# A change to a kernel

A Trainium2 kernel in raw Bass. Each change is traced through the code before it is run; then its result is given, and at the end why.

## The inputs

From the reference program:

~~~python
kernel_name = 'mk_decoder_postln_d1_seqx_r2_098e56'
~~~

The reference program's inputs, by name, type and shape:

~~~text
x: float32 [4, 1024, 512]
ctx_1024: float32 [4, 1024, 512]
mask_BxSxS2_ik1: int32 [4, 1024, 1024]
L0_attn_Wa: float32 [512, 16]
L0_attn_ba: float32 [16]
L0_attn_We: float32 [512, 16]
L0_attn_be: float32 [16]
L0_attn_Wi: float32 [512, 512]
L0_attn_Wo: float32 [512, 512]
L0_attn_Wv: float32 [512, 512]
L0_attn_Wout: float32 [512, 512]
L0_attn_chi: float32 [16]
L0_attn_beta_p: float32 [16]
L0_attn_iv_p: float32 [16]
L0_attn_ov_p: float32 [16]
L0_xattn_Wq: float32 [512, 512]
L0_xattn_bq: float32 [512]
L0_xattn_Wk: float32 [512, 512]
L0_xattn_bk: float32 [512]
L0_xattn_Wv: float32 [512, 512]
L0_xattn_bv: float32 [512]
L0_xattn_Wo: float32 [512, 512]
L0_xattn_bo: float32 [512]
L0_ffn_sim_matrix: float32 [512, 16]
L0_ffn_gates: float32 [16]
L0_ffn_q_proj: float32 [16, 512, 64]
L0_ffn_k_proj: float32 [16, 512, 64]
L0_ffn_v_proj: float32 [16, 512, 64]
L0_ffn_o_proj: float32 [16, 64, 512]
~~~

## The kernel

This version passes the check below. Parts that the changes do not touch are left out, as marked.

~~~python
import math
from contextlib import ExitStack
import concourse.bass as bass
from concourse import mybir
P = 128
B, S, D, H = 4, 1024, 512, 16
DH = D // H
KT = D // P
TT = S // P
CH = 512
NC_ = S // CH
HALF = TT // NC_
PAIRS = H // 2
VW = DH + 2
EPS = 1e-5
SCALE = DH ** -0.5
MASKED = -57344.0 * 16384.0
ABSENT = -1e8
STACK_DMAS = 6
SLOTS = 3
PRING = 4
ALU = mybir.AluOpType
ACT = mybir.ActivationFunctionType
AX = mybir.AxisListType
# ... lines 25 to 29 left out
def attention_steps(masked):
    smax = lambda p: [("smax", p, h, t, c) for h in range(2) for t in range(TT) for c in range(NC_)]
    steps = [("Q", g, c) for g in range(KT) for c in range(NC_)]
# ... lines 33 to 40 left out
    for n, step in enumerate(rest):
# ... lines 42 to 49 left out
    GAPS = 4
# ... lines 51 to 93 left out
def attention(nc, masked, io):
    steps = attention_steps(masked)
    uses = [s for s in steps if s[0] not in ("st", "pv")]
    PER = len(uses) // 2
# ... lines 98 to 100 left out
    with ctx:
# ... lines 102 to 104 left out
        ctx.enter_context(nc.sbuf_tensor(f"arena{int(masked)}", [P, size], mybir.dt.uint8))
        start = -(-base // 64) * 64
        wide = {F32: 4, F32R: 4, BF16: 2, FP8: 1, I32: 4}
        def sb(name, shape, dt=F32, at=None):
            n = wide[dt]
            for k in shape[1:]:
                n *= k
            if at is None:
                at = start + used[0]
                used[0] += -(-n // 64) * 64
                assert used[0] + 64 <= size, (name, used[0], size)
            t = nc.alloc_sbuf_tensor_at(f"{name}_{int(masked)}", shape, dt, offset=at)
            place[name] = at
            return t
        place = {}
        sem = lambda n: ctx.enter_context(nc.semaphore(f"{n}_{int(masked)}"))
        stack = sb("stack", [P, SLOTS, 4, S], F32R)
        x_hi = stack[:, 1, :, :]
# ... lines 123 to 131 left out
        stage = sb("stage", [P, 2, S])
        u = sb("u", [P, NC_, CH])
        r = sb("r", [P, TT, 2])
        eye = sb("eye", [P, P])
# ... lines 136 to 141 left out
        mv = sb("mv", [P, TT, 2])
        sd = sb("sd", [P, TT])
        rstd = sb("rstd", [P, TT])
        tmp = sb("tmp", [P, TT])
# ... lines 146 to 155 left out
            ones = sb("ones", [P, 1])
# ... lines 157 to 172 left out
        psum = lambda n, shape: ctx.enter_context(nc.psum_tensor(f"{n}_{int(masked)}", shape, F32))
# ... lines 174 to 180 left out
        work_full = [sem(f"work_full{b}") for b in range(2)]
        work_free = [sem(f"work_free{b}") for b in range(2)]
        stage_full = [sem(f"stage_full{b}") for b in range(2)]
        stage_free = sem("stage_free")
        hi_split = sem("hi_split")
        chunk_ready = sem("chunk_ready")
        proj_done = sem("proj_done")
# ... lines 188 to 199 left out
        res_in = sem("res_in")
# ... lines 201 to 204 left out
        var_ready = sem("var_ready")
        sd_ready = sem("sd_ready")
        x_ready = sem("x_ready")
        stored = sem("stored")
# ... lines 209 to 229 left out
        NCH = len(chunks)
        upto = lambda what: max(n for n, c in enumerate(chunks) if c[0] == what) + 1
        def chunk_parts(what, k):
            if what in ("x", "x2"):
                return x_hi[:, k, :], x_lo[:, k, :]
            w = w1 if what in ("wq", "wv") else w0
            half = lambda part: w[:, part, 2 * k:2 * k + 2, :].rearrange("p k n -> p (k n)")
            return half(0), half(1)
        def wait_full(eng, i, step):
            n = use_no[step]
            eng.wait_ge(work_full[n % 2], i * PER + n // 2 + 1)
            return work[n % 2], work_free[n % 2]
        def alone(eng):
            eng.sem_inc(apart, 1)
        def chunks_of(what):
            return [n for n in range(NCH) if chunks[n][0] == what]
        SHARED = len([c for c in chunks if c[0] in shared])
        def nth_in_slot(n):
            return len([m for m in range(n + 1) if m % 2 == n % 2])
        def wait_place(eng, i, what):
            if what == "wq":
                eng.wait_ge(pv_done, 1 + i * PAIRS * TT)
            else:
                eng.wait_ge(proj_done, 1 + i * 4 + 1)
            eng.wait_ge(chunk_ready, i * NCH + chunks_of(what)[0])
# ... lines 255 to 317 left out
                def max_row(p):
                    sp.wait_ge(mrow_ready, i * PAIRS + p + 1)
                    alone(sp)
                    sp.dma_start(stack[3 * DH:3 * DH + 1, p % SLOTS, 0:2, :].bitcast(F32),
                                 mrow[:, :].bitcast(F32)).then_inc(mrow_in[p % SLOTS], 16)
# ... lines 323 to 343 left out
            def split(raw, hi, lo):
                pool.tensor_scalar(hi, raw, 1.0, 0.0, ALU.mult, ALU.add)
                pool.drain()
                return pool.tensor_tensor(lo, raw, hi.bitcast(F32), ALU.subtract)
# ... lines 348 to 439 left out
                def parts(out, hi_l, lo_l, hi_r, lo_r):
                    for k in range(KT):
                        for n, (a, b) in enumerate(((hi_l, hi_r), (hi_l, lo_r), (lo_l, hi_r))):
                            last = pe.matmul(out, a(k), b(k), start=(k == 0 and n == 0),
                                             stop=(k == KT - 1 and n == 2))
                    return last
                def smax_ready(p):
                    s = p % SLOTS
                    pe.wait_ge(stacked[s], (i * len(pair_slots[s]) + pair_slots[s].index(p) + 1) * STACK_DMAS * 16)
# ... lines 449 to 594 left out
                def split_hi(what):
                    wait_place(act, i, what)
                    alone(act)
                    for n in chunks_of(what):
                        act.wait_ge(stage_full[n % 2], (i * (NCH // 2) + nth_in_slot(n)) * 16)
                        act.activation(chunk_parts(*chunks[n])[0], stage[:, n % 2, :], ACT.Copy).then_inc(hi_split, 1)
                def load_mask_pieces(src, pieces):
                    for n in pieces:
                        t, c = n // NC_ % TT, n % NC_
                        act.wait_ge(mstage_free, 1 + i * 2 * NC_ * TT + max(n - 1, 0))
                        alone(act)
                        act.dma_start(mstage[:, n % 2, :],
                                      src[bass.ds(i, 1), t * P:(t + 1) * P, c * CH:(c + 1) * CH]
                                      .rearrange("b p s -> (b p) s")).then_inc(mstage_full[n % 2], 16)
# ... lines 609 to 691 left out
        def _(dve):
# ... lines 693 to 729 left out
            with dve.Fori(0, B) as i:
                def take_sums(p):
                    alone(dve)
                    dve.drain()
                    dve.wait_ge(pv_done, 1 + i * PAIRS * TT + (p + 1) * TT)
                    for c in range(NC_):
                        if masked:
                            dve.tensor_copy(u[:, c, :], acc[:, c, :]).then_inc(u_ready, 1)
                        else:
                            dve.wait_ge(apx_ready, (i * PAIRS + p) * NC_ + c + 1)
                            dve.tensor_tensor(u[:, c, :], acc[:, c, :], apx[:, c, :], ALU.mult).then_inc(u_ready, 1)
                def split_lo(what):
                    wait_place(dve, i, what)
                    alone(dve)
                    for j, n in enumerate(chunks_of(what)):
                        hi, lo = chunk_parts(*chunks[n])
                        dve.wait_ge(hi_split, i * SHARED + (len(chunks_of("wq")) if what == "x2" else 0) + j + 1)
                        alone(dve)
                        dve.tensor_tensor(lo, stage[:, n % 2, :], hi.bitcast(F32), ALU.subtract)\
                           .then_inc(stage_free, 1)
                        dve.drain().then_inc(chunk_ready, 1)
                def maxima(p):
                    if p > 0:
                        n = use_no[("mneg", p - 1)]
                        dve.wait_ge(work_full[n % 2], i * PER + n // 2 + 1)
                    alone(dve)
                    dve.drain()
                    m = mx[:, p % 2, :].rearrange("p (n c) -> p n c", c=NC_)
                    if masked:
                        dve.tensor_tensor(mm[:, :], m[:, :, 0], m[:, :, 1], ALU.max)
                        dve.drain()
                        if p == 0:
                            dve.tensor_scalar(none[:, :], mm[:, 0:TT], ABSENT, None, ALU.is_lt)
                            dve.drain()
                        dve.tensor_scalar(mm[:, :], mm[:, :], ABSENT, None, ALU.max).then_inc(mm_ready, 1)
                    else:
                        dve.tensor_tensor(mm[:, :], m[:, :, 0], m[:, :, 1], ALU.max).then_inc(mm_ready, 1)
                for step in steps:
                    kind = step[0]
# ... lines 769 to 786 left out
                    if kind == "V":
# ... lines 788 to 790 left out
                        if masked:
                            dve.tensor_tensor(v_ext[:, t, :, 0:DH], val,
                                              bv[:, :].rearrange("p (h d) -> p h d", h=H), ALU.add).then_inc(free, 1)
                        else:
                            dve.tensor_tensor(v_ext[:, t, :, 0:DH], val,
                                              gate[:, t, :].unsqueeze(2).to_broadcast([P, H, DH]),
                                              ALU.mult).then_inc(free, 1)
                    elif kind == "EX":
                        bank, free = wait_full(dve, i, step)
                        c = step[1]
                        z = gate_t[0:2 * H, c * CH:(c + 1) * CH]
                        dve.tensor_scalar(z, bank[0:2 * H, :], bsm[:, 0:1], -87.0, ALU.add, ALU.max).then_inc(free, 1)
                        dve.drain().then_inc(gate_sum, 1)
                        dve.wait_ge(gate_exp, i * NC_ + c + 1)
# ... lines 805 to 815 left out
                    elif kind == "smax":
# ... lines 817 to 824 left out
                        else:
                            dve.tensor_reduce(mx[:, p % 2, j:j + 1], bank[:, :], AX.X, ALU.max).then_inc(free, 1)
                        if (h, t, c) == (1, TT - 1, NC_ - 1):
                            maxima(p)
                    elif kind == "CS":
                        bank, free = wait_full(dve, i, step)
                        dve.tensor_scalar(vmean[:, :], bank[:, 0:KT], 1.0 / S, None, ALU.mult).then_inc(free, 1)
                        dve.drain()
                        wide_mean = vmean[:, :].unsqueeze(2).to_broadcast([P, KT, P])
# ... lines 834 to 847 left out
                    elif kind == "den":
                        bank, free = wait_full(dve, i, step)
                        dve.reciprocal(r[:, :, :].rearrange("p t h -> p (t h)"), bank[:, 0:2 * TT]).then_inc(free, 1)
                        dve.drain().then_inc(r_ready, 1)
                    elif kind == "bc":
# ... lines 853 to 862 left out
                    elif kind == "out":
                        t = step[1]
                        bank, free = wait_full(dve, i, step)
                        if t == 0:
                            dve.wait_ge(res_in, i * 16 + 16)
                        dve.tensor_tensor(y[:, t, :], bank[:, :], y[:, t, :], ALU.add).then_inc(free, 1)
                        dve.drain()
                        dve.bn_stats(stats[:, :], y[:, t, :])
# ... lines 871 to 873 left out
                        if t == HALF or t == TT - 1:
                            half = slice(c * HALF, (c + 1) * HALF)
                            dve.drain()
                            dve.tensor_scalar(tmp[:, half], mv[:, half, 1], EPS, None, ALU.add).then_inc(var_ready, 1)
                        if t in (HALF + 1, TT - 1):
                            dve.wait_ge(sd_ready, i * NC_ + c + 1)
                            half = slice(c * HALF, (c + 1) * HALF)
                            alone(dve)
# ... lines 882 to 891 left out
                        if t > HALF:
                            ready = range((t - HALF - 1) * 2, (t - HALF) * 2) if t < TT - 1 else range(HALF, TT)
                            for q in ready:
                                dve.tensor_scalar(y[:, q, :], y[:, q, :], mv[:, q, 0:1], rstd[:, q:q + 1],
                                                  ALU.subtract, ALU.mult).then_inc(x_ready, 1)
E = 16
HD = 64
WIDE = E * HD
FK = WIDE // P
RING = 4
INV = HD ** -0.5
XC = 256
def ffn_steps():
    steps = [("LG",)] + [("proj", w, t) for w in range(6) for t in range(TT)]
    steps += [("turn", n) for n in range(TT // 2)]
    halves = lambda qt: range(1 if qt < TT // 2 else 2)
    for n in range(TT + 2):
        if 2 <= n:
            steps += [("mixed_t", n - 2, g) for g in range(2)]
        if n < TT:
            steps += [("score", n, c) for c in halves(n)]
        if 1 <= n <= TT:
            steps += [("prob_t", n - 1, c) for c in halves(n - 1)]
        if 2 <= n:
            steps.append(("out", n - 2))
        if 1 <= n <= TT:
            steps.append(("pv", n - 1))
    while len(steps) % RING:
        steps.append(("pad", len(steps) % RING))
    return steps
def expert_layer(nc, io):
    steps = ffn_steps()
    PER = len(steps) // RING
    use_no = {s: n for n, s in enumerate(steps)}
    ctx = ExitStack()
    with ctx:
# ... lines 928 to 930 left out
        ctx.enter_context(nc.sbuf_tensor("arena_e", [P, size], mybir.dt.uint8))
        def sb(name, shape, dt=F32, at=None):
            n = 4
            for k in shape[1:]:
                n *= k
            if at is None:
                at = start + used[0]
                used[0] += -(-n // 64) * 64
                assert used[0] + 64 <= size, (name, used[0], size)
            place[name] = at
            return nc.alloc_sbuf_tensor_at(f"{name}_e", shape, dt, offset=at)
        place = {}
        sem = lambda n: ctx.enter_context(nc.semaphore(f"{n}_e"))
        w_in = sb("w_in", [P, 6, 2, KT, CH], F32R)
        w_out = sb("w_out", [P, 2, FK, D], F32R)
        x = sb("x", [P, 2, KT, S], F32R)
        prob = sb("prob", [P, 2, S], at=place["x"])
        prob_t = sb("prob_t", [P, TT, P], at=place["x"] + 8 * S)
        mixed = sb("mixed", [P, E, HD], at=place["x"] + 12 * S)
        mixed_t = sb("mixed_t", [P, 2, FK, P], F32R, at=place["x"] + 16 * S)
        y = sb("y", [P, TT, D])
        weighted = sb("weighted", [P, 2, CH])
        part = sb("part", [P, HD])
        qkv = sb("qkv", [P, 3, TT, HD])
        q_t = sb("q_t", [HD, S])
        k_t = sb("k_t", [HD, S])
        stage = sb("stage", [P, 2, XC])
        w_stage = sb("w_stage", [P, 2, CH])
        eye = sb("eye", [P, P])
        causal = sb("causal", [P, P])
        lower = sb("lower", [P, E, E])
        square = sb("square", [P, CH], at=place["weighted"])
        sim_raw = sb("sim_raw", [P, KT, E])
        sim_sq = sb("sim_sq", [P, KT, E])
        sim = sb("sim", [P, 2, KT, E], F32R)
        ones = sb("ones", [P, P])
# ... lines 967 to 972 left out
        small = sb("small", [P, 10, TT])
# ... lines 974 to 978 left out
        mv = sb("mv", [P, TT, 2])
        sd = sb("sd", [P, TT])
        rstd = sb("rstd", [P, TT])
        tmp = sb("tmp", [P, TT])
        bank_of = [ctx.enter_context(nc.psum_tensor(f"work{b}_e", [P, CH], F32)) for b in range(RING)]
# ... lines 984 to 987 left out
        work_full = [sem(f"work_full{b}") for b in range(RING)]
        work_free = [sem(f"work_free{b}") for b in range(RING)]
        stage_full = [sem(f"stage_full{b}") for b in range(2)]
        stage_free = sem("stage_free")
        w_hi = sem("w_hi")
        w_ready = sem("w_ready")
        x_over = sem("x_over")
        x_full = [sem(f"x_full{b}") for b in range(2)]
        x_free = sem("x_free")
        x_ready = sem("x_ready")
        proj_done = sem("proj_done")
        res_in = sem("res_in")
        squares = sem("squares")
        roots = sem("roots")
        lg_ready = sem("lg_ready")
        exp_ready = sem("exp_ready")
# ... lines 1004 to 1011 left out
        var_ready = sem("var_ready")
        sd_ready = sem("sd_ready")
        y_ready = sem("y_ready")
        stored = sem("stored")
        w_chunks = [(w, k) for w in range(6) for k in range(KT)] + [(6, k) for k in range(FK)]
        NW = len(w_chunks)
        NX = KT * S // XC
        halves = lambda qt: range(1 if qt < TT // 2 else 2)
        keys = lambda qt, c: min(CH, (qt + 1) * P - c * CH)
        scored = lambda qt: sum(len(halves(q)) for q in range(qt + 1))
        SC = scored(TT - 1)
        def wait_full(eng, i, step):
            n = use_no[step]
            eng.wait_ge(work_full[n % RING], i * PER + n // RING + 1)
            return bank_of[n % RING], work_free[n % RING]
        def alone(eng):
            eng.sem_inc(apart, 1)
        block = ctx.enter_context(nc.Block("experts"))
        @block.sync
        def _(sp):
            for t, src in ((eye, io["eye"]), (causal, io["causal"])):
                sp.dma_start(t[:, :], src).then_inc(const_in, 16)
            sp.dma_start(lower[:, :, :], io["lower"].partition_broadcast(P)).then_inc(const_in, 16)
            sp.dma_start(gates[:, :], io["gates"].partition_broadcast(P)).then_inc(const_in, 16)
            sp.dma_start(sim_raw[:, :, :], io["sim"].rearrange("(k p) e -> p k e", p=P)).then_inc(const_in, 16)
            def load_x(i):
                for n in range(NX):
                    k, c = n // (S // XC), n % (S // XC)
                    sp.wait_ge(x_free, 1 + i * NX + max(n - 1, 0))
                    alone(sp)
                    sp.dma_start(stage[:, n % 2, :], io["src_t"][bass.ds(i, 1), k * P:(k + 1) * P, c * XC:(c + 1) * XC]
                                 .rearrange("b p s -> (b p) s")).then_inc(x_full[n % 2], 16)
            for n, (w, k) in enumerate(w_chunks):
                if n >= 2:
                    sp.wait_ge(stage_free, n - 1)
                if w < 6:
                    src = io[("wq", "wk", "wv")[w // 2]][k * P:(k + 1) * P, (w % 2) * CH:(w % 2 + 1) * CH]
                else:
                    src = io["wo"][k * P:(k + 1) * P, :]
                sp.dma_start(w_stage[:, n % 2, :], src).then_inc(stage_full[n % 2], 16)
            sp.wait_ge(setup, 3)
            with sp.Fori(0, B) as i:
                sp.wait_ge(stored, 1 + i * 16)
                alone(sp)
                sp.dma_start(y[:, :, :], io["res"][bass.ds(i, 1), :, :].rearrange("b (t p) d -> p (b t) d", p=P))\
                  .then_inc(res_in, 16)
                load_x(i)
                sp.wait_ge(y_ready, i * TT + TT)
                alone(sp)
                sp.dma_start(io["out"][bass.ds(i, 1), :, :].rearrange("b (t p) d -> p (b t) d", p=P), y[:, :, :])\
                  .then_inc(stored, 16)
            sp.wait_ge(stored, 1 + B * 16)
        @block.gpsimd
        def _(pool):
            for count in (*work_free, x_over, x_free, stored):
                pool.sem_inc(count, 1)
            pool.drain().then_inc(setup, 1)
            pool.wait_ge(setup, 3)
            with pool.Fori(0, B) as i:
                pool.wait_ge(x_over, 1 + i)
                alone(pool)
                for n in range(NX):
                    k, c = n // (S // XC), n % (S // XC)
                    pool.wait_ge(x_full[n % 2], (i * (NX // 2) + n // 2 + 1) * 16)
                    alone(pool)
                    hi, lo = (x[:, part, k, c * XC:(c + 1) * XC] for part in range(2))
                    pool.tensor_scalar(hi, stage[:, n % 2, :], 1.0, 0.0, ALU.mult, ALU.add)
                    pool.drain()
                    pool.tensor_tensor(lo, stage[:, n % 2, :], hi.bitcast(F32), ALU.subtract).then_inc(x_free, 1)
                pool.drain().then_inc(x_ready, 1)
        @block.tensor
        def _(pe):
            pe.wait_ge(setup, 3)
# ... lines 1085 to 1089 left out
            with pe.Fori(0, B) as i:
                def parts(out, hi_l, lo_l, hi_r, lo_r, tiles=KT):
                    for k in range(tiles):
                        for n, (a, b) in enumerate(((hi_l, hi_r), (hi_l, lo_r), (lo_l, hi_r))):
                            last = pe.matmul(out, a(k), b(k), start=(k == 0 and n == 0),
                                             stop=(k == tiles - 1 and n == 2))
                    return last
                for n, step in enumerate(steps):
                    kind = step[0]
                    bank = bank_of[n % RING]
                    pe.wait_ge(work_free[n % RING], 1 + i * PER + n // RING)
                    if kind == "LG":
                        pe.wait_ge(x_ready, i + 1)
                        for t in range(TT):
                            last = parts(bank[:, t * E:(t + 1) * E], lambda k: x[:, 0, k, t * P:(t + 1) * P],
                                         lambda k: x[:, 1, k, t * P:(t + 1) * P],
                                         lambda k: sim[:, 0, k, :], lambda k: sim[:, 1, k, :])
                    elif kind == "proj":
                        _, w, t = step
                        if t == 0:
                            pe.wait_ge(w_ready, (w + 1) * KT)
                        last = parts(bank[:, :], lambda k: x[:, 0, k, t * P:(t + 1) * P],
                                     lambda k: x[:, 1, k, t * P:(t + 1) * P],
                                     lambda k: w_in[:, w, 0, k, :], lambda k: w_in[:, w, 1, k, :])
# ... lines 1114 to 1146 left out
                    elif kind == "out":
                        qt = step[1]
                        pe.wait_ge(lo_ready, (i * TT + qt + 1) * 2)
                        if qt == 0:
                            pe.wait_ge(w_ready, NW)
                        last = parts(bank[:, :], lambda k: mixed_t[:, 0, k, :], lambda k: mixed_t[:, 1, k, :],
                                     lambda k: w_out[:, 0, k, :], lambda k: w_out[:, 1, k, :], FK)
                    elif kind == "pad":
                        last = pe.matmul(bank[:, 0:P], ones[:, :], eye[:, :], start=True, stop=True)
                    last.then_inc(work_full[n % RING], 1)
                    if step == ("out", TT - 1):
                        pe.drain().then_inc(x_over, 1)
        @block.scalar
        def _(act):
# ... lines 1161 to 1163 left out
            act.activation(norm[:, 2, :], gates[:, :], ACT.Exp, scale=-1.0)
            act.drain().then_inc(norm_sem, 1)
            act.wait_ge(setup, 3)
            for n, (w, k) in enumerate(w_chunks):
                act.wait_ge(stage_full[n % 2], 16 * (n // 2 + 1))
                hi = w_in[:, w, 0, k, :] if w < 6 else w_out[:, 0, k, :]
                act.activation(hi, w_stage[:, n % 2, :], ACT.Copy).then_inc(w_hi, 1)
            with act.Fori(0, B) as i:
                for step in steps:
                    kind = step[0]
                    if kind == "LG":
                        act.wait_ge(res_in, i * 16 + 16)
                        for t in range(TT):
                            act.activation(square[:, :], y[:, t, :], ACT.Square, accum_out=small[:, 0, t:t + 1])
                            act.drain()
                        act.activation(small[:, 1, :], small[:, 0, :], ACT.Sqrt)
                        act.drain().then_inc(roots, 1)
                        act.wait_ge(lg_ready, i + 1)
                        act.activation(pick[:, :, :], pick[:, :, :], ACT.Exp)
                        act.drain().then_inc(exp_ready, 1)
                    elif kind == "turn":
# ... lines 1185 to 1199 left out
                    elif kind == "prob_t":
                        _, qt, c = step
                        bank, free = wait_full(act, i, step)
                        act.activation(prob_t[:, c * 4:c * 4 + keys(qt, c) // P, :].rearrange("p k n -> p (k n)"),
                                       bank[:, 0:keys(qt, c)], ACT.Copy).then_inc(free, 1)
                        if c == halves(qt)[-1]:
                            act.drain().then_inc(prob_t_ready, 1)
                    elif kind == "mixed_t":
                        _, qt, g = step
                        n = use_no[step]
                        act.wait_ge(work_full[n % RING], i * PER + n // RING + 1)
                        act.activation(mixed_t[:, 0, g * 4:g * 4 + 4, :].rearrange("p k n -> p (k n)"),
                                       bank_of[n % RING][:, :], ACT.Copy)
                        act.drain().then_inc(hi_ready, 1)
                    elif kind == "pad":
                        bank, free = wait_full(act, i, step)
                        alone(act)
                        act.drain().then_inc(free, 1)
                    if step == ("out", TT - 1):
                        act.wait_ge(var_ready, i + 1)
                        act.activation(sd[:, :], tmp[:, :], ACT.Sqrt).then_inc(sd_ready, 1)
        @block.vector
        def _(dve):
            dve.memset(ones[:, :], 1.0)
# ... lines 1224 to 1233 left out
            def better_root(out, sq, root, hold):
                dve.tensor_scalar(root, root, 1e-12, None, ALU.max)
                dve.drain()
                dve.reciprocal(hold, root)
                dve.drain()
                dve.tensor_tensor(hold, hold, sq, ALU.mult)
                dve.drain()
                dve.tensor_tensor(hold, hold, root, ALU.add)
                dve.drain()
                dve.tensor_scalar(out, hold, 0.5, 1e-12, ALU.mult, ALU.max)
                dve.drain()
# ... lines 1245 to 1253 left out
            dve.drain()
            dve.tensor_tensor(sim[:, 1, :, :], sim_sq[:, :, :], sim[:, 0, :, :].bitcast(F32), ALU.subtract)
            dve.drain().then_inc(norm_sem, 1)
            for n, (w, k) in enumerate(w_chunks):
                dve.wait_ge(w_hi, n + 1)
                hi, lo = (w_in[:, w, part_, k, :] if w < 6 else w_out[:, part_, k, :] for part_ in range(2))
                dve.tensor_tensor(lo, w_stage[:, n % 2, :], hi.bitcast(F32), ALU.subtract).then_inc(stage_free, 1)
                dve.drain().then_inc(w_ready, 1)
            with dve.Fori(0, B) as i:
                for step in steps:
                    kind = step[0]
                    if kind == "LG":
                        bank, free = wait_full(dve, i, step)
                        dve.wait_ge(roots, i + 1)
                        alone(dve)
# ... lines 1269 to 1323 left out
                    elif kind == "proj":
# ... lines 1325 to 1327 left out
                        dve.tensor_tensor(prod.rearrange("p (e d) -> p e d", d=HD),
                                          bank[:, :].rearrange("p (e d) -> p e d", d=HD),
                                          rw[:, t, (w % 2) * 8:(w % 2) * 8 + 8].unsqueeze(2)
                                          .to_broadcast([P, 8, HD]), ALU.mult).then_inc(free, 1)
                        dve.drain()
                        target = qkv[:, w // 2, t, :] if w % 2 == 0 else part[:, :]
# ... lines 1334 to 1375 left out
                    elif kind == "mixed_t":
# ... lines 1377 to 1380 left out
                        dve.tensor_tensor(dst(1), bank_of[n % RING][:, :], dst(0).bitcast(F32), ALU.subtract)\
                           .then_inc(work_free[n % RING], 1)
                        dve.drain().then_inc(lo_ready, 1)
                    elif kind == "out":
                        t = step[1]
                        bank, free = wait_full(dve, i, step)
                        dve.tensor_tensor(y[:, t, :], bank[:, :], y[:, t, :], ALU.add).then_inc(free, 1)
                        dve.drain()
                        dve.bn_stats(stats[:, :], y[:, t, :])
                        dve.drain()
                        dve.bn_aggr(mv[:, t, :], stats[:, :])
                        if t == TT - 1:
                            dve.drain()
                            dve.tensor_scalar(tmp[:, :], mv[:, :, 1], EPS, None, ALU.add).then_inc(var_ready, 1)
                            dve.wait_ge(sd_ready, i + 1)
                            dve.reciprocal(rstd[:, :], sd[:, :])
                            dve.drain()
                            dve.tensor_tensor(sd[:, :], rstd[:, :], rstd[:, :], ALU.mult)
                            dve.drain()
                            dve.tensor_tensor(sd[:, :], sd[:, :], tmp[:, :], ALU.mult)
                            dve.drain()
                            dve.tensor_scalar(sd[:, :], sd[:, :], -0.5, 1.5, ALU.mult, ALU.add)
                            dve.drain()
                            dve.tensor_tensor(rstd[:, :], rstd[:, :], sd[:, :], ALU.mult)
                            dve.drain()
                            for q in range(TT):
                                dve.tensor_scalar(y[:, q, :], y[:, q, :], mv[:, q, 0:1], rstd[:, q:q + 1],
                                                  ALU.subtract, ALU.mult).then_inc(y_ready, 1)
def constants():
    import numpy as np
    eye = np.eye(P, dtype=np.float32)
    sel = {}
    for masked in (False, True):
        m = np.zeros((P, 2), np.float32)
        for h in range(2):
            m[64 * h + DH, h] = 1.0
            m[64 * h + DH + (2 if masked else 1), h] = 1.0
        sel[masked] = m
    sign = np.where(np.arange(P) % DH < DH // 2, 1.0, -1.0).astype(np.float32).reshape(P, 1)
    ap = np.zeros((2 * H + 1, PAIRS, P), np.float32)
    for p in range(PAIRS):
        for h in range(2):
            ap[2 * p + h, p, 64 * h:64 * h + DH + 1] = 1.0
            ap[2 * H, p, 64 * h + DH + 1] = 1.0
    return {"eye": eye, "neg_eye": -eye, "sel_den1": sel[False], "sel_den2": sel[True], "sel_ap": ap, "sign": sign,
            "causal": np.where(np.arange(P)[None, :] > np.arange(P)[:, None], np.float32(-1e30), np.float32(0)),
            "lower": np.tril(np.ones((E, E), np.float32), -1)}
def turned(a, axes):
    import numpy as np
    return np.ascontiguousarray(np.transpose(a, axes))
def program(nc, ins, out):
    scratch = lambda name, shape: nc.dram_tensor(name, shape, F32).ap()
# ... lines 1433 to 1436 left out
        wv=ins["L0_attn_Wv"], wo=ins["L0_attn_Wout"], wo_swapped=ins["Wout_swapped"],
# ... lines 1438 to 1447 left out
        src_t=x2_t, res=x2, sim=ins["L0_ffn_sim_matrix"], gates=ins["L0_ffn_gates"], wq=ins["q_proj_t"],
        wk=ins["k_proj_t"], wv=ins["v_proj_t"], wo=ins["o_proj"], out=out, eye=ins["eye"],
        causal=ins["causal"], lower=ins["lower"]))
def kernel(**inputs):
# ... lines 1452 to 1471 left out
    ins = {name: nc.dram_tensor(name, a.shape, mybir.dt.from_np(a.dtype), kind="ExternalInput").ap()
           for name, a in arrays.items()}
    out = nc.dram_tensor("out", (B, S, D), F32, kind="ExternalOutput").ap()
# ... lines 1475 to 1478 left out
~~~

## The check

Each version is built for the chip and then run in the instruction-level simulator with its race detector on. The run must end, and the outputs must be finite and agree with the reference within bounds. A version can fail by a data race, a semaphore race, a deadlock, NaN or inf, wrong values, a read of memory that it has not written, or a refusal by the build. The simulator fills memory that was never written with NaN and refuses most reads of bytes that still belong to an earlier tile. The race detector takes semaphore waits and drains, with what follows from them, as order. Queue order serves between TensorE's matmuls and transposes, except in the row-tile case below; on another engine it does not order a compute instruction's write after an earlier compute instruction's read, whatever the distance. It also counts as data races, when nothing orders them, two engines on one PSUM bank and 32-partition quadrant, reads included; two matmuls from different row tiles of one tiling mode into one bank and quadrant; and two Pool instructions in which different Q7 cores both read or both write the same 16 partitions, the cores being counted from each operand's start partition. A wait on an engine's compute instruction covers its earlier compute instructions. Most reads of SBUF or PSUM bytes last written under another tensor's name are refused, padding included.

## Change 1, to the kernel above

~~~diff
--- before.py
+++ after.py
@@ -898,11 +898,10 @@
 HD = 64
 WIDE = E * HD
 FK = WIDE // P
-RING = 4
+RING = 8
 INV = HD ** -0.5
-XC = 256
 def ffn_steps():
-    steps = [("LG",)] + [("proj", w, t) for w in range(6) for t in range(TT)]
+    steps = [("SQ",), ("LT", 0), ("LT", 1), ("LG",)] + [("proj", w, t) for w in range(6) for t in range(TT)]
     steps += [("turn", n) for n in range(TT // 2)]
     halves = lambda qt: range(1 if qt < TT // 2 else 2)
     for n in range(TT + 2):
@@ -945,21 +944,21 @@
         w_out = sb("w_out", [P, 2, FK, D], F32R)
         x = sb("x", [P, 2, KT, S], F32R)
         prob = sb("prob", [P, 2, S], at=place["x"])
-        prob_t = sb("prob_t", [P, TT, P], at=place["x"] + 8 * S)
-        mixed = sb("mixed", [P, E, HD], at=place["x"] + 12 * S)
-        mixed_t = sb("mixed_t", [P, 2, FK, P], F32R, at=place["x"] + 16 * S)
+        mixed_t = sb("mixed_t", [P, 2, FK, P], F32R, at=place["x"] + 8 * S)
+        prob_t = sb("prob_t", [P, TT, P])
         y = sb("y", [P, TT, D])
+        w_stage = sb("w_stage", [P, 2, KT, CH], at=place["y"])
         weighted = sb("weighted", [P, 2, CH])
+        mixed = sb("mixed", [P, E, HD], at=place["weighted"])
+        lg_t = sb("lg_t", [E, S], at=place["weighted"])
         part = sb("part", [P, HD])
         qkv = sb("qkv", [P, 3, TT, HD])
         q_t = sb("q_t", [HD, S])
         k_t = sb("k_t", [HD, S])
-        stage = sb("stage", [P, 2, XC])
-        w_stage = sb("w_stage", [P, 2, CH])
         eye = sb("eye", [P, P])
         causal = sb("causal", [P, P])
         lower = sb("lower", [P, E, E])
-        square = sb("square", [P, CH], at=place["weighted"])
+        squares = sb("squares", [P, 2, S], at=place["q_t"])
         sim_raw = sb("sim_raw", [P, KT, E])
         sim_sq = sb("sim_sq", [P, KT, E])
         sim = sb("sim", [P, 2, KT, E], F32R)
@@ -992,12 +991,16 @@
         w_hi = sem("w_hi")
         w_ready = sem("w_ready")
         x_over = sem("x_over")
-        x_full = [sem(f"x_full{b}") for b in range(2)]
-        x_free = sem("x_free")
+        x_raw = sem("x_raw")
+        x_hi = sem("x_hi")
+        squared = sem("squared")
+        squares_used = sem("squares_used")
+        scores_done = sem("scores_done")
+        sums_in = sem("sums_in")
+        lt_ready = sem("lt_ready")
         x_ready = sem("x_ready")
         proj_done = sem("proj_done")
         res_in = sem("res_in")
-        squares = sem("squares")
         roots = sem("roots")
         lg_ready = sem("lg_ready")
         exp_ready = sem("exp_ready")
@@ -1013,9 +1016,9 @@
         sd_ready = sem("sd_ready")
         y_ready = sem("y_ready")
         stored = sem("stored")
-        w_chunks = [(w, k) for w in range(6) for k in range(KT)] + [(6, k) for k in range(FK)]
+        w_chunks = [w_in[:, w, :, :, :] for w in range(6)]
+        w_chunks += [w_out[:, :, n * KT:(n + 1) * KT, :] for n in range(FK // KT)]
         NW = len(w_chunks)
-        NX = KT * S // XC
         halves = lambda qt: range(1 if qt < TT // 2 else 2)
         keys = lambda qt, c: min(CH, (qt + 1) * P - c * CH)
         scored = lambda qt: sum(len(halves(q)) for q in range(qt + 1))
@@ -1035,50 +1038,57 @@
             sp.dma_start(gates[:, :], io["gates"].partition_broadcast(P)).then_inc(const_in, 16)
             sp.dma_start(sim_raw[:, :, :], io["sim"].rearrange("(k p) e -> p k e", p=P)).then_inc(const_in, 16)
             def load_x(i):
-                for n in range(NX):
-                    k, c = n // (S // XC), n % (S // XC)
-                    sp.wait_ge(x_free, 1 + i * NX + max(n - 1, 0))
-                    alone(sp)
-                    sp.dma_start(stage[:, n % 2, :], io["src_t"][bass.ds(i, 1), k * P:(k + 1) * P, c * XC:(c + 1) * XC]
-                                 .rearrange("b p s -> (b p) s")).then_inc(x_full[n % 2], 16)
-            for n, (w, k) in enumerate(w_chunks):
+                sp.dma_start(x[:, 1, :, :].bitcast(F32), io["src_t"][bass.ds(i, 1), :, :]
+                             .rearrange("b (k p) s -> p (b k) s", p=P)).then_inc(x_raw, 16)
+            def load_res(i):
+                sp.dma_start(y[:, :, :], io["res"][bass.ds(i, 1), :, :].rearrange("b (t p) d -> p (b t) d", p=P))\
+                  .then_inc(res_in, 16)
+            def store(i):
+                sp.dma_start(io["out"][bass.ds(i, 1), :, :].rearrange("b (t p) d -> p (b t) d", p=P), y[:, :, :])\
+                  .then_inc(stored, 16)
+            for n in range(NW):
+                if n == 1:
+                    load_x(0)
                 if n >= 2:
                     sp.wait_ge(stage_free, n - 1)
-                if w < 6:
-                    src = io[("wq", "wk", "wv")[w // 2]][k * P:(k + 1) * P, (w % 2) * CH:(w % 2 + 1) * CH]
+                if n < 6:
+                    src = io[("wq", "wk", "wv")[n // 2]][:, (n % 2) * CH:(n % 2 + 1) * CH]
                 else:
-                    src = io["wo"][k * P:(k + 1) * P, :]
-                sp.dma_start(w_stage[:, n % 2, :], src).then_inc(stage_full[n % 2], 16)
+                    src = io["wo"][(n - 6) * D:(n - 5) * D, :]
+                sp.dma_start(w_stage[:, n % 2, :, :], src.rearrange("(k p) n -> p k n", p=P))\
+                  .then_inc(stage_full[n % 2], 16)
+            sp.wait_ge(stage_free, NW)
+            load_res(0)
             sp.wait_ge(setup, 3)
-            with sp.Fori(0, B) as i:
-                sp.wait_ge(stored, 1 + i * 16)
+            with sp.Fori(0, B - 1) as i:
+                sp.wait_ge(proj_done, i + 1)
                 alone(sp)
-                sp.dma_start(y[:, :, :], io["res"][bass.ds(i, 1), :, :].rearrange("b (t p) d -> p (b t) d", p=P))\
-                  .then_inc(res_in, 16)
-                load_x(i)
+                load_x(i + 1)
                 sp.wait_ge(y_ready, i * TT + TT)
                 alone(sp)
-                sp.dma_start(io["out"][bass.ds(i, 1), :, :].rearrange("b (t p) d -> p (b t) d", p=P), y[:, :, :])\
-                  .then_inc(stored, 16)
+                store(i)
+                sp.wait_ge(stored, 1 + (i + 1) * 16)
+                alone(sp)
+                load_res(i + 1)
+            sp.wait_ge(y_ready, B * TT)
+            store(B - 1)
             sp.wait_ge(stored, 1 + B * 16)
         @block.gpsimd
         def _(pool):
-            for count in (*work_free, x_over, x_free, stored):
+            for count in (*work_free, x_over, squares_used, scores_done, stored):
                 pool.sem_inc(count, 1)
             pool.drain().then_inc(setup, 1)
             pool.wait_ge(setup, 3)
             with pool.Fori(0, B) as i:
-                pool.wait_ge(x_over, 1 + i)
+                pool.wait_ge(scores_done, 1 + i)
+                pool.wait_ge(x_raw, i * 16 + 16)
                 alone(pool)
-                for n in range(NX):
-                    k, c = n // (S // XC), n % (S // XC)
-                    pool.wait_ge(x_full[n % 2], (i * (NX // 2) + n // 2 + 1) * 16)
-                    alone(pool)
-                    hi, lo = (x[:, part, k, c * XC:(c + 1) * XC] for part in range(2))
-                    pool.tensor_scalar(hi, stage[:, n % 2, :], 1.0, 0.0, ALU.mult, ALU.add)
-                    pool.drain()
-                    pool.tensor_tensor(lo, stage[:, n % 2, :], hi.bitcast(F32), ALU.subtract).then_inc(x_free, 1)
-                pool.drain().then_inc(x_ready, 1)
+                for k in range(KT):
+                    if k >= 2:
+                        pool.wait_ge(squares_used, 1 + i * KT + k - 1)
+                        alone(pool)
+                    raw = x[:, 1, k, :].bitcast(F32)
+                    pool.tensor_tensor(squares[:, k % 2, :], raw, raw, ALU.mult).then_inc(squared, 1)
         @block.tensor
         def _(pe):
             pe.wait_ge(setup, 3)
@@ -1098,16 +1108,29 @@
                     kind = step[0]
                     bank = bank_of[n % RING]
                     pe.wait_ge(work_free[n % RING], 1 + i * PER + n // RING)
-                    if kind == "LG":
-                        pe.wait_ge(x_ready, i + 1)
+                    if kind == "SQ":
+                        for k in range(KT):
+                            pe.wait_ge(squared, i * KT + k + 1)
+                            alone(pe)
+                            for t in range(TT):
+                                last = pe.matmul(bank[:, k * TT + t:k * TT + t + 1], squares[:, k % 2, t * P:(t + 1) * P],
+                                                 ones[:, 0:1], start=True, stop=True)
+                            pe.drain().then_inc(squares_used, 1)
+                    elif kind == "LT":
+                        c = step[1]
+                        pe.wait_ge(x_ready, (i + 1) * KT)
+                        last = parts(bank[0:E, :], lambda k: sim[:, 0, k, :], lambda k: sim[:, 1, k, :],
+                                     lambda k: x[:, 0, k, c * CH:(c + 1) * CH],
+                                     lambda k: x[:, 1, k, c * CH:(c + 1) * CH])
+                    elif kind == "LG":
+                        pe.wait_ge(lt_ready, i + 1)
                         for t in range(TT):
-                            last = parts(bank[:, t * E:(t + 1) * E], lambda k: x[:, 0, k, t * P:(t + 1) * P],
-                                         lambda k: x[:, 1, k, t * P:(t + 1) * P],
-                                         lambda k: sim[:, 0, k, :], lambda k: sim[:, 1, k, :])
+                            last = pe.matmul(bank[:, t * E:(t + 1) * E], lg_t[:, t * P:(t + 1) * P], eye[0:E, 0:E],
+                                             start=True, stop=True)
                     elif kind == "proj":
                         _, w, t = step
                         if t == 0:
-                            pe.wait_ge(w_ready, (w + 1) * KT)
+                            pe.wait_ge(w_ready, w + 1)
                         last = parts(bank[:, :], lambda k: x[:, 0, k, t * P:(t + 1) * P],
                                      lambda k: x[:, 1, k, t * P:(t + 1) * P],
                                      lambda k: w_in[:, w, 0, k, :], lambda k: w_in[:, w, 1, k, :])
@@ -1153,7 +1176,11 @@
                                      lambda k: w_out[:, 0, k, :], lambda k: w_out[:, 1, k, :], FK)
                     elif kind == "pad":
                         last = pe.matmul(bank[:, 0:P], ones[:, :], eye[:, :], start=True, stop=True)
-                    last.then_inc(work_full[n % RING], 1)
+                    (pe.drain() if kind == "SQ" else last).then_inc(work_full[n % RING], 1)
+                    if step == ("proj", 5, TT - 1):
+                        pe.drain().then_inc(proj_done, 1)
+                    if step == ("score", TT - 1, 1):
+                        pe.drain().then_inc(scores_done, 1)
                     if step == ("out", TT - 1):
                         pe.drain().then_inc(x_over, 1)
         @block.scalar
@@ -1164,20 +1191,28 @@
             act.activation(norm[:, 2, :], gates[:, :], ACT.Exp, scale=-1.0)
             act.drain().then_inc(norm_sem, 1)
             act.wait_ge(setup, 3)
-            for n, (w, k) in enumerate(w_chunks):
+            for n, w in enumerate(w_chunks):
                 act.wait_ge(stage_full[n % 2], 16 * (n // 2 + 1))
-                hi = w_in[:, w, 0, k, :] if w < 6 else w_out[:, 0, k, :]
-                act.activation(hi, w_stage[:, n % 2, :], ACT.Copy).then_inc(w_hi, 1)
+                act.activation(w[:, 0, :, :], w_stage[:, n % 2, :, :], ACT.Copy).then_inc(w_hi, 1)
             with act.Fori(0, B) as i:
+                act.wait_ge(x_over, 1 + i)
+                act.wait_ge(x_raw, i * 16 + 16)
+                alone(act)
+                for k in range(KT):
+                    act.activation(x[:, 0, k, :], x[:, 1, k, :].bitcast(F32), ACT.Copy).then_inc(x_hi, 1)
                 for step in steps:
                     kind = step[0]
-                    if kind == "LG":
-                        act.wait_ge(res_in, i * 16 + 16)
-                        for t in range(TT):
-                            act.activation(square[:, :], y[:, t, :], ACT.Square, accum_out=small[:, 0, t:t + 1])
-                            act.drain()
+                    if kind == "SQ":
+                        act.wait_ge(sums_in, i + 1)
                         act.activation(small[:, 1, :], small[:, 0, :], ACT.Sqrt)
                         act.drain().then_inc(roots, 1)
+                    elif kind == "LT":
+                        bank, free = wait_full(act, i, step)
+                        c = step[1]
+                        act.activation(lg_t[:, c * CH:(c + 1) * CH], bank[0:E, :], ACT.Copy).then_inc(free, 1)
+                        if c == 1:
+                            act.drain().then_inc(lt_ready, 1)
+                    elif kind == "LG":
                         act.wait_ge(lg_ready, i + 1)
                         act.activation(pick[:, :, :], pick[:, :, :], ACT.Exp)
                         act.drain().then_inc(exp_ready, 1)
@@ -1215,9 +1250,11 @@
                         bank, free = wait_full(act, i, step)
                         alone(act)
                         act.drain().then_inc(free, 1)
-                    if step == ("out", TT - 1):
-                        act.wait_ge(var_ready, i + 1)
-                        act.activation(sd[:, :], tmp[:, :], ACT.Sqrt).then_inc(sd_ready, 1)
+                    if step in (("out", HALF), ("out", TT - 1)):
+                        c = step[1] // (TT - 1)
+                        half = slice(c * HALF, (c + 1) * HALF)
+                        act.wait_ge(var_ready, i * NC_ + c + 1)
+                        act.activation(sd[:, half], tmp[:, half], ACT.Sqrt).then_inc(sd_ready, 1)
         @block.vector
         def _(dve):
             dve.memset(ones[:, :], 1.0)
@@ -1254,15 +1291,27 @@
             dve.drain()
             dve.tensor_tensor(sim[:, 1, :, :], sim_sq[:, :, :], sim[:, 0, :, :].bitcast(F32), ALU.subtract)
             dve.drain().then_inc(norm_sem, 1)
-            for n, (w, k) in enumerate(w_chunks):
+            for n, w in enumerate(w_chunks):
                 dve.wait_ge(w_hi, n + 1)
-                hi, lo = (w_in[:, w, part_, k, :] if w < 6 else w_out[:, part_, k, :] for part_ in range(2))
-                dve.tensor_tensor(lo, w_stage[:, n % 2, :], hi.bitcast(F32), ALU.subtract).then_inc(stage_free, 1)
+                dve.tensor_tensor(w[:, 1, :, :], w_stage[:, n % 2, :, :], w[:, 0, :, :].bitcast(F32), ALU.subtract)\
+                   .then_inc(stage_free, 1)
                 dve.drain().then_inc(w_ready, 1)
             with dve.Fori(0, B) as i:
+                for k in range(KT):
+                    dve.wait_ge(x_hi, i * KT + k + 1)
+                    dve.wait_ge(squared, i * KT + k + 1)
+                    alone(dve)
+                    lo = x[:, 1, k, :]
+                    dve.tensor_tensor(lo, lo.bitcast(F32), x[:, 0, k, :].bitcast(F32), ALU.subtract)
+                    dve.drain().then_inc(x_ready, 1)
                 for step in steps:
                     kind = step[0]
-                    if kind == "LG":
+                    if kind == "SQ":
+                        bank, free = wait_full(dve, i, step)
+                        dve.tensor_reduce(small[:, 0, :], bank[:, 0:KT * TT].rearrange("p (k t) -> p t k", k=KT), AX.X,
+                                          ALU.add).then_inc(free, 1)
+                        dve.drain().then_inc(sums_in, 1)
+                    elif kind == "LG":
                         bank, free = wait_full(dve, i, step)
                         dve.wait_ge(roots, i + 1)
                         alone(dve)
@@ -1384,26 +1433,36 @@
                     elif kind == "out":
                         t = step[1]
                         bank, free = wait_full(dve, i, step)
+                        if t == 0:
+                            dve.wait_ge(res_in, i * 16 + 16)
+                            alone(dve)
                         dve.tensor_tensor(y[:, t, :], bank[:, :], y[:, t, :], ALU.add).then_inc(free, 1)
                         dve.drain()
                         dve.bn_stats(stats[:, :], y[:, t, :])
                         dve.drain()
                         dve.bn_aggr(mv[:, t, :], stats[:, :])
-                        if t == TT - 1:
-                            dve.drain()
-                            dve.tensor_scalar(tmp[:, :], mv[:, :, 1], EPS, None, ALU.add).then_inc(var_ready, 1)
-                            dve.wait_ge(sd_ready, i + 1)
-                            dve.reciprocal(rstd[:, :], sd[:, :])
-                            dve.drain()
-                            dve.tensor_tensor(sd[:, :], rstd[:, :], rstd[:, :], ALU.mult)
-                            dve.drain()
-                            dve.tensor_tensor(sd[:, :], sd[:, :], tmp[:, :], ALU.mult)
-                            dve.drain()
-                            dve.tensor_scalar(sd[:, :], sd[:, :], -0.5, 1.5, ALU.mult, ALU.add)
-                            dve.drain()
-                            dve.tensor_tensor(rstd[:, :], rstd[:, :], sd[:, :], ALU.mult)
-                            dve.drain()
-                            for q in range(TT):
+                        c = t // (TT - 1)
+                        if t == HALF or t == TT - 1:
+                            half = slice(c * HALF, (c + 1) * HALF)
+                            dve.drain()
+                            dve.tensor_scalar(tmp[:, half], mv[:, half, 1], EPS, None, ALU.add).then_inc(var_ready, 1)
+                        if t in (HALF + 1, TT - 1):
+                            dve.wait_ge(sd_ready, i * NC_ + c + 1)
+                            half = slice(c * HALF, (c + 1) * HALF)
+                            alone(dve)
+                            dve.reciprocal(rstd[:, half], sd[:, half])
+                            dve.drain()
+                            dve.tensor_tensor(sd[:, half], rstd[:, half], rstd[:, half], ALU.mult)
+                            dve.drain()
+                            dve.tensor_tensor(sd[:, half], sd[:, half], tmp[:, half], ALU.mult)
+                            dve.drain()
+                            dve.tensor_scalar(sd[:, half], sd[:, half], -0.5, 1.5, ALU.mult, ALU.add)
+                            dve.drain()
+                            dve.tensor_tensor(rstd[:, half], rstd[:, half], sd[:, half], ALU.mult)
+                            dve.drain()
+                        if t > HALF:
+                            ready = range((t - HALF - 1) * 2, (t - HALF) * 2) if t < TT - 1 else range(HALF, TT)
+                            for q in ready:
                                 dve.tensor_scalar(y[:, q, :], y[:, q, :], mv[:, q, 0:1], rstd[:, q:q + 1],
                                                   ALU.subtract, ALU.mult).then_inc(y_ready, 1)
 def constants():
~~~

### Trace

1. The hunks, in order.
 - Constants: `RING` 4→8, `XC` dropped, and steps `SQ`, `LT 0`, `LT 1` put before `LG`.
 - SBUF: `mixed_t` to x+8S; `prob_t` gets its own bytes; `w_stage` becomes [P,2,KT,CH] over `y`; `mixed` and `lg_t` lie over `weighted`; `squares` over `q_t`/`k_t`; `stage` and `square` go.
 - Semaphores: `x_raw`, `x_hi`, `squared`, `squares_used`, `scores_done`, `sums_in`, `lt_ready` are added; `x_full`, `x_free` and the old `squares` go. `w_chunks` becomes 8 large views.
 - SP: one-DMA loads of x, prefetched; residual and store helpers; loop to B-1 plus a tail.
 - Pool: squares only. PE: SQ, LT, a transposing LG, `proj_done`, `scores_done`. ACT: the hi split, square roots, LT copies, halved sd. DVE: the lo split, SQ reduce, halved layer norm.

2. Steps and banks. The count is 4 + 48 + 4 + (16 mixed_t + 12 score + 12 prob_t + 8 out + 8 pv) = 112, and 112 % 8 = 0, so `PER` = 14 and no pad is made. The old count was 109 with three pads. Eight [P,512] F32 tensors are exactly the eight 2 KiB banks. Does every step still free its bank once? SQ: the DVE reduce `.then_inc(free, 1)`. LT: the ACT copy. LG: DVE as before, in lines left out. ACT's LG branch never took a bank. Successive uses of one `work_free` are chained through PE's wait and `work_full`, so the mix of DVE and ACT increments stays ordered.

3. Space. `prob_t` adds 4096 bytes; `stage` (2048) and the old `w_stage` (4096) leave. The total falls. Overlays: new `w_stage` 2·4·512·4 = 16384 = `y` (8·512·4). `squares` 8192 = `q_t` 4096 + `k_t` 4096, allocated next to each other. `mixed` and `lg_t` are 4096 = `weighted`. `prob` takes x bytes 0–8191 and `mixed_t` 8192–16383, which is precisely x part 0; part 1 is now x alone.

4. Weights. For n<6 the source is [512,512] viewed as [128,4,512]; for n=6,7 rows 0–511 and 512–1023 of `wo` go to `w_out[:, :, 0:4]` and `[4:8]`. n=2 waits `stage_free` ≥ 1, n=7 waits 6: slot n%2 was released by n-2. ACT's read of the slot precedes the DVE one through `w_hi`, and DVE's increment frees it. PE waits `w_ready, w + 1` for w up to 5, and `NW` = 8 before `out`. `load_res(0)` comes after `sp.wait_ge(stage_free, NW)`, so y overwrites only finished bytes.

5. x prefetch. Could `load_x(i + 1)` overwrite part 1 while somebody still reads it? It waits `proj_done` ≥ i+1, set by a PE drain after ("proj",5,7). PE passed `x_ready` ≥ (i+1)·4, which DVE raised after `x_hi` (ACT has read) and `squared` (Pool has read). All readers are behind that one wait. Trips: load_x(0) outside, then i=0,1,2 load 1,2,3, so `bass.ds` tops out at 3. `x_raw` is 16, 32, 48, 64, and each reader's wait is chained before the next load's increments.

6. Part 0. ACT writes hi after `x_over` ≥ 1+i. PE raises it by a drain after `out` 7, behind its reads of `prob` and `mixed_t`; DVE's read of `dst(0)` precedes `lo_ready`, on which `out` waited. In the other direction `mixed_t` is written after `work_full` of its step, behind every `proj` read. ACT rewrites all four k rows each trip, so no read meets another tensor's name.

7. The DVE lo split is in place: `lo` is both output and first input, element by element, with a drain before `x_ready`. Both operands start at partition 0, and it writes F32R as the old Pool instruction did.

8. `squares`. Pool k=0,1 go at once, k=2 waits 1+4i+1, k=3 waits 1+4i+2. The counter starts at 1 and PE adds one per k by drain, so k=2 needs k=0's matmuls done. For i=1 the first write waits `scores_done` ≥ 2, set after ("score",7,1), the last reader of `q_t`/`k_t`. Later writes of `q_t` come at `turn`, after PE's SQ. Is there a cycle? DVE lo k=2 needs Pool k=2, which needs PE's SQ k=0, which needs only Pool k=0 and a free bank 0. No wait of SQ depends on DVE's lo.

9. SQ arithmetic. lhsT is [128 d, 128 s], rhs `ones[:, 0:1]`, out column k·8+t; each is a complete start/stop group. The Trainium skill's page on PSUM says `first_mm` clears bits, not data, so earlier columns survive. `p (k t) -> p t k` gives [P,8,4], reduced over k into `small[:, 0, :]`. The `work_full` increment is on a PE drain. ACT waits `sums_in`; DVE's LG waits `roots`. The next write of `small[:, 0, :]` follows `roots` and many DVE drains.

10. LT and LG. LT writes `bank[0:16, :]` with K=128 and M=16. ACT copies both halves to `lg_t`, drains, and raises `lt_ready`. LG multiplies `lg_t` [16,128] by `eye[0:16,0:16]`, giving [128,16] at column t·16, the layout DVE's LG had. In the next trip ACT overwrites bytes last held by `mixed`; its LT wait covers PE's older mixed_t reads. DVE's first `weighted` write is behind a proj `work_full`, so behind LG. `mixed` returns at `pv`, many DVE drains after `weighted`'s reduces; the exact pv lines are left out.

11. Does a depth of eight release a hazard that four covered? PE's own order covers `prob_t`, `mixed` and `mixed_t`: each writer waits for a PE step issued after the last PE read. Scratch of the score lines is left out. Score n follows PE's mixed_t n-2, which needs DVE's pv n-2, so that distance does not come from the ring.

12. Layer norm halves. HALF=4: t=4 gives c=0 and `var_ready` 2i+1; ACT at ("out",4) waits it. t=5 waits `sd_ready` 2i+1 and computes rows 0–3. t=7 gives c=1, with 2i+2. Normalised rows: t=5 → 0,1; t=6 → 2,3; t=7 → 4..7, eight `y_ready` increments, matching i·8+8. ACT's wait at `out` 4 needs only DVE work whose ACT inputs precede it, so no cycle arises. `mv` is drained before each half is read.

13. SP tail. `stored` starts at 1; load_res(i+1) waits 1+(i+1)·16, so y is not refilled under a store. DVE waits `res_in` 16(i+1) at `out` 0, before its first y access. The last store waits 32 on `y_ready`, and the end waits 65 on `stored`. `load_x(0)` precedes the `setup` wait, but it targets arena bytes that nothing in this block has touched before and DRAM of the earlier block, as the weight loads also precede it.

14. No fault was found. The riskiest new access is the prefetch into x part 1, closed by `sp.wait_ge(proj_done, i + 1)`; next is `squares` over `q_t`/`k_t`, closed by `pool.wait_ge(scores_done, 1 + i)`. Residual doubt rests on the left-out score, pv and setup lines. The forecast is a pass.

Verdict before the run: it passes the check (chance of passing: 82 in 100).

### Result

The version passed the check.

## Why change 1 passed

A near version failed with a data race:

~~~text
RaceCondition: Single-core race (core 0)
READ(y_e_12477) without proper synchronization with prior op WRITE(y_e_12477) that updates res_in_e to 16, but this READ only waited on res_in_e >= 0. The prior op is SDMA packets on HWDGE queue of SP (qSPDynamicHW) engines 0,1,2,3,4,5,6,7,8,9,10,11,12,13,14,15 (#617 on engine 0).
Prior Instruction I-12533 :  SP DMACopy wait:S[stage_free_e]>=8 out=[dt.float32@y_e_12477_set:[[4096, 128], [512, 8], [1, 512]]] in=[dt.float32@x2_set:[[512, 128], [65536, 8], [1, 512]]] queue=qSPDynamicHW mode=Copy oob_is_err=True cce_op=AluOpType.bypass single_packet=False ant_dge_precooked=True  update:S[res_in_e]+=16
[cut]
~~~

From that version to this one:

~~~diff
--- before.py
+++ after.py
@@ -1434,4 +1434,7 @@
                         t = step[1]
                         bank, free = wait_full(dve, i, step)
+                        if t == 0:
+                            dve.wait_ge(res_in, i * 16 + 16)
+                            alone(dve)
                         dve.tensor_tensor(y[:, t, :], bank[:, :], y[:, t, :], ALU.add).then_inc(free, 1)
                         dve.drain()
~~~

It could most easily have broken at the residual in `y`. Before the change ACT's LG branch held the wait, `act.wait_ge(res_in, i * 16 + 16)`, ahead of its Square reads of `y`; `roots` then carried that order to DVE. The change takes the row sums from `squares` instead and deletes both the Square reads and that wait, so nothing at SQ or LG touches `res_in` any more. The first toucher of `y` in a trip is now DVE's `tensor_tensor(y[:, t, :], bank[:, :], y[:, t, :], ALU.add)` at `out` 0. The line that holds it is `dve.wait_ge(res_in, i * 16 + 16)` under `if t == 0`.

The near version lacks only that guard and the `alone(dve)` after it. Its message names I-12533, the SP DMA that waits `stage_free_e` >= 8, which is `load_res(0)` (`NW` is 8), and a READ of `y` that "only waited on res_in_e >= 0". The reader is likely that DVE add at `out` 0; the message as printed does not name it. The rule comes from the message and the stated check: only waits and drains, with what follows from them, order a DMA's write before another engine's read. The Trainium skill's DMA page agrees that data has landed only at the full 16. The near version has the same gap in trips 1 to 3, but the message shows only trip 0's load.

On a chip. No chip run of this version is shown, and a pass in the simulator leaves that open.

The trace in hindsight. The forecast was right. Step 13 decided it: it places DVE's wait of 16(i+1) on `res_in` before its first `y` access at `out` 0, the line the near version lacks. It did not set this beside the wait removed from ACT's LG branch, and step 14 put the prefetch first as the risk. The recount agrees: 112 steps, `PER` 14, eight `y_ready` increments a trip, 32 and 65 at the end. Steps 2 (DVE's LG release of its bank), 10 (`mixed`, `weighted`) and 11 (score and pv scratch) leaned partly on left-out lines. The pass settles those doubts for the simulator only.

To carry over. When a change deletes an engine's read of a DMA-filled buffer together with its semaphore wait, check that the next engine to touch that buffer still waits on the DMA itself or on another engine's signal that follows such a wait, since it may have been ordered only through the deleted wait.
